# A change to a kernel

A Trainium2 kernel in Tile for eight cores. Each change is traced through the code before it is run; then its result is given, and at the end why.

## The inputs

From the reference program:

~~~python
kernel_name = 'mk_seq_preln_d1_jaxref_r8_e00280'
~~~

The reference program's inputs, by name, type and shape, before any split over the cores:

~~~text
L0_attn_x: bfloat16 [4, 1024, 128]
L0_attn_w_qkv: bfloat16 [128, 384]
L0_attn_b_qkv: bfloat16 [384]
L0_attn_w_out: bfloat16 [128, 128]
L0_attn_b_out: bfloat16 [128]
L0_attn_w1_rpe: bfloat16 [1, 32]
L0_attn_b1_rpe: bfloat16 [32]
L0_attn_w2_rpe: bfloat16 [32, 16]
L0_attn_b2_rpe: bfloat16 [16]
L0_ffn_router_w: bfloat16 [8, 128]
L0_ffn_w_gate: bfloat16 [8, 128, 256]
L0_ffn_w_up: bfloat16 [8, 128, 256]
L0_ffn_w_down: bfloat16 [8, 256, 128]
~~~

## The kernel

This version passes the check below.

~~~python
import contextlib
import numpy as np
import concourse.bass as bass
from concourse import mybir
F32 = mybir.dt.float32
BF16 = mybir.dt.bfloat16
U32 = mybir.dt.uint32
ACT = mybir.ActivationFunctionType
ALU = mybir.AluOpType
ET = mybir.EngineType
H = 16
TR = 896
NW = 640
def input_shard_spec():
    return {"L0_attn_x": (("core_a", "core_b"), None, None)}
def _bf16(a):
    import ml_dtypes
    return np.asarray(a, np.float32).astype(ml_dtypes.bfloat16)
def _consts(nc):
    def grp(off):
        r = np.concatenate([np.arange(NW) + off, np.arange(NW) + 512 + off]).astype(np.float32)
        rel = (np.sign(r) * np.log1p(np.abs(r))).astype(np.float32)
        return np.repeat(rel.reshape(2, 1, NW), 32, axis=1).reshape(64, NW)
    relc = np.concatenate([grp(-511), grp(-1023), grp(1)], axis=0)
    hm = np.zeros((128, 16), np.float32)
    for h in range(H):
        hm[8 * h : 8 * h + 8, h] = 1.0 / np.sqrt(8.0)
    pack = np.concatenate(
        [np.eye(128, dtype=np.float32), hm, np.tile(np.arange(8, dtype=np.float32), (128, 1))], axis=1
    )
    return (
        nc.inline_tensor(np.ascontiguousarray(relc), name="relc"),
        nc.inline_tensor(np.ascontiguousarray(pack), name="cpack"),
        nc.inline_tensor(_bf16(np.concatenate([np.eye(128), np.eye(128)[::-1]], axis=1)), name="identb"),
    )
def _rep(ap, n):
    return bass.AP(ap.tensor, ap.offset, [[0, n]] + [list(d) for d in ap.ap])
def kernel(tc, ins, outs):
    nc = tc.nc
    out = outs[0]
    x = ins["L0_attn_x"]
    relc_d, cpack_d, identb_d = _consts(nc)
    eg_d = [nc.dram_tensor("eg0", [32, NW], BF16), nc.dram_tensor("eg1", [32, NW], BF16)]
    with contextlib.ExitStack() as es:
        cst = es.enter_context(tc.tile_pool(name="cst", bufs=1))
        wk = es.enter_context(tc.tile_pool(name="wk", bufs=3))
        pp = es.enter_context(tc.tile_pool(name="pp", bufs=8))
        pq = es.enter_context(tc.tile_pool(name="pq", bufs=3))
        ps = es.enter_context(tc.tile_pool(name="ps", bufs=2, space=bass.MemoryType.PSUM))
        pm = es.enter_context(tc.tile_pool(name="pm", bufs=2, space=bass.MemoryType.PSUM))
        po = es.enter_context(tc.tile_pool(name="po", bufs=1, space=bass.MemoryType.PSUM))
        es.enter_context(tc.manual_schedule(engines={ET.PE, ET.Activation, ET.DVE, ET.Pool, ET.SP}))
        def psS(dtype=F32):
            return ps.tile([128, 1024 if dtype == F32 else 2048], dtype, tag="S", name="S")
        def psM(dtype=F32):
            return pm.tile([128, 512 if dtype == F32 else 1024], dtype, tag="M", name="M")
        def ct(shape, dtype, name):
            return cst.tile(shape, dtype, name=name)
        relo = ct([64, NW], F32, "relo")
        relt = ct([128, NW], F32, "relt")
        xt = ct([128, 8, 128], BF16, "xt")
        nc.sync.dma_start(out=relo[:], in_=relc_d[0:64, :])
        pid = nc.sync.partition_id()
        half = pid % 2
        t0 = half * 512
        nc.sync.dma_start(out=xt[:, 0, :], in_=x[0, bass.ds(t0, 128), :])
        nc.sync.dma_start(
            out=xt[:, 1:4, :], in_=x[0, bass.ds(t0 + 128, 384), :].rearrange("(n p) c -> p n c", p=128)
        )
        nc.sync.dma_start(
            out=xt[:, 4:8, :], in_=x[0, bass.ds(512 - t0, 512), :].rearrange("(n p) c -> p n c", p=128)
        )
        nc.sync.dma_start(out=relt[64:128, :], in_=relc_d[bass.ds(half * 64 + 64, 64), :])
        w1c = ct([128, 1], BF16, "w1c")
        b1c = ct([128, 1], BF16, "b1c")
        w2c = ct([128, 16], BF16, "w2c")
        b2c = ct([32, 1], BF16, "b2c")
        wqkv = ct([128, 384], BF16, "wqkv")
        identbj = ct([128, 256], BF16, "identb_s")
        bqk = ct([128, 3], BF16, "bqk")
        nc.scalar.dma_start(out=w1c[:], in_=_rep(ins["L0_attn_w1_rpe"].rearrange("o h -> h o"), 4))
        nc.scalar.dma_start(out=b1c[:], in_=_rep(ins["L0_attn_b1_rpe"].rearrange("(h o) -> h o", o=1), 4))
        warm = ct([1, 2], F32, "warm")
        warm2 = ct([1, 2], F32, "warm2")
        nc.vector.memset(warm[:], 0.5)
        nc.scalar.activation(out=warm2[:], in_=warm[:], func=ACT.Exp)
        nc.scalar.dma_start(out=wqkv[:], in_=ins["L0_attn_w_qkv"][:, :])
        nc.scalar.dma_start(out=identbj[:], in_=identb_d[:, :])
        nc.scalar.dma_start(out=bqk[:], in_=ins["L0_attn_b_qkv"].rearrange("(k p) -> p k", p=128))
        identb = identbj[:, 0:128]
        identj = identbj[:, 128:256]
        warmp = ct([1, 2], F32, "warmp")
        nc.gpsimd.tensor_tensor(out=warmp[:], in0=warm[:], in1=warm[:], op=ALU.pow)
        nc.gpsimd.dma_start(out=w2c[:], in_=_rep(ins["L0_attn_w2_rpe"][:, :], 4))
        nc.gpsimd.dma_start(out=b2c[:], in_=_rep(ins["L0_attn_b2_rpe"].rearrange("(h o) -> h o", o=1), 2))
        nhalf = ct([128, 8], F32, "nhalf")
        nc.vector.memset(nhalf[:], -0.5)
        ones1 = ct([1, 128], BF16, "ones1")
        nc.vector.memset(ones1[:], 1.0)
        w2b = ct([128, 2, 16], F32, "w2b")
        nc.vector.memset(w2b[:], 0.0)
        vaug = ct([128, 8, H, 9], BF16, "vaug")
        nc.vector.memset(vaug[:], 1.0)
        w1f = ct([128, 1], F32, "w1f")
        b1f = ct([128, 1], F32, "b1f")
        b2f = ct([32, 1], F32, "b2f")
        nc.vector.tensor_copy(out=w1f[:], in_=w1c[:])
        nc.vector.tensor_copy(out=b1f[:], in_=b1c[:])
        for c in range(4):
            s = slice(32 * c, 32 * c + 32)
            nc.vector.tensor_copy(out=w2b[s, c % 2, :], in_=w2c[s, :])
        nc.vector.tensor_copy(out=b2f[:], in_=b2c[:])
        hid = ct([128, NW], F32, "hid")
        egs = [ct([32, NW], BF16, "egs0"), ct([32, NW], BF16, "egs1")]
        tab = [ct([128, H, TR], BF16, "tab0"), ct([128, H, TR], BF16, "tab1")]
        def bias_hid(reg, rel):
            s = slice(64 * reg, 64 * reg + 64)
            nc.scalar.activation(out=hid[s, :], in_=rel, func=ACT.Relu, scale=w1f[s, :], bias=b1f[s, :])
        def bias_mm(reg):
            s = slice(64 * reg, 64 * reg + 64)
            f = psS()
            for a, b in ((0, 512), (512, NW)):
                nc.tensor.matmul(
                    out=f[0:32, a:b],
                    lhsT=w2b[s].rearrange("p a b -> p (a b)"),
                    rhs=hid[s, a:b],
                    start=True,
                    stop=True,
                )
            return f
        def bias_exp(reg, f):
            nc.scalar.activation(out=egs[reg][:], in_=f[0:32, 0:NW], func=ACT.Exp, bias=b2f[:])
            nc.sync.dma_start(out=eg_d[reg][:, :], in_=egs[reg][:])
        def table(reg, c0, c1):
            g = c0 // 512
            src = eg_d[reg][16 * g : 16 * g + 16, c0 - 512 * g : c1 - 512 * g]
            src = bass.AP(src.tensor, src.offset, [[1, 128]] + [list(d) for d in src.ap])
            nc.sync.dma_start(out=tab[reg][:, :, c0:c1], in_=src)
        st = ct([128, 8, 6], F32, "st")
        mv = ct([128, 8, 2], F32, "mv")
        ve = ct([128, 8], F32, "ve")
        rstd = ct([128, 8], F32, "rstd")
        xn = ct([128, 8, 128], BF16, "xn")
        xnT = ct([128, 1024], BF16, "xnT")
        def ln_stats(a, b):
            for n in range(a, b):
                nc.vector.bn_stats(out=st[:, n, :], in_=xt[:, n, :])
                nc.vector.bn_aggr(out=mv[:, n, :], in_=st[:, n, :])
            nc.vector.tensor_scalar(
                out=ve[:, a:b], in0=mv[:, a:b, 1], scalar1=1e-5, scalar2=None, op0=ALU.add
            )
            nc.gpsimd.tensor_tensor(out=rstd[:, a:b], in0=ve[:, a:b], in1=nhalf[:, a:b], op=ALU.pow)
        def ln_apply(a, b):
            for n in range(a, b):
                nc.vector.tensor_scalar(
                    out=xn[:, n, :],
                    in0=xt[:, n, :],
                    scalar1=mv[:, n, 0:1],
                    scalar2=rstd[:, n : n + 1],
                    op0=ALU.subtract,
                    op1=ALU.mult,
                )
        def ln_transpose(a, b):
            tp = psM(BF16)
            for n in range(a, b):
                nc.tensor.transpose(out=tp[:, 128 * (n - a) : 128 * (n - a) + 128], in_=xn[:, n, :], identity=identj)
            return tp
        KT = ct([128, 1024], BF16, "KT")
        qT = ct([128, 512], BF16, "qT")
        qexp = ct([128, 4, H, 128], BF16, "qexp")
        bf = ct([128, 1], F32, "bf")
        def mm_k(ps_, a, b):
            nc.tensor.matmul(out=ps_, lhsT=wqkv[:, 128:256], rhs=xnT[:, 128 * a : 128 * b], start=True, stop=True)
        def mm_q(ps_, a, b):
            nc.tensor.matmul(out=ps_, lhsT=wqkv[:, 0:128], rhs=xnT[:, 128 * a : 128 * b], start=True, stop=True)
        def mm_v(ps_, a, b):
            for n in range(a, b):
                nc.tensor.matmul(
                    out=ps_[:, 128 * (n - a) : 128 * (n - a) + 128],
                    lhsT=xnT[:, 128 * n : 128 * n + 128],
                    rhs=wqkv[:, 256:384],
                    start=True,
                    stop=True,
                )
        def ev_q(ps_, a, b):
            n = b - a
            nc.scalar.activation(
                out=qT[:, 128 * a : 128 * b].rearrange("p (n c) -> p n c", n=n),
                in_=ps_.rearrange("p (n c) -> p n c", n=n)[:, :, ::-1],
                func=ACT.Identity,
                bias=bf[:],
            )
        def ev_v(ps_, a, b):
            nc.scalar.copy(
                out=vaug[:, a:b, :, 0:8].rearrange("p n h d -> p (n h) d"),
                in_=ps_.rearrange("p (m d) -> p m d", d=8),
            )
        def q_mask(h, a, b):
            nc.vector.tensor_scalar(
                out=qexp[:, a:b, h, :],
                in0=qT[:, 128 * a : 128 * b].rearrange("p (n c) -> p n c", n=b - a),
                scalar1=hmask[:, h : h + 1],
                scalar2=None,
                op0=ALU.mult,
            )
        O_tiles = {}
        P_tiles = {}
        pend_mul, pend_av = [], []
        n_mul = [0]
        def kb_of(kp_, k):
            return (3, 7)[kp_ // 2] - 2 * (kp_ % 2) - k
        def unit_qk(qt, kp_, k, o):
            S = psS()
            kb = kb_of(kp_, k)
            for i in range(2):
                nc.tensor.matmul(
                    out=S[:, 512 * i : 512 * i + 512],
                    lhsT=KT[:, 128 * kb : 128 * kb + 128],
                    rhs=qexp[:, qt, 8 * o + 4 * i : 8 * o + 4 * i + 4, :],
                    start=True,
                    stop=True,
                )
            return S
        def unit_exp(qt, kp_, k, o, S):
            key = (qt, kp_, o)
            if key not in P_tiles:
                P_tiles[key] = [pp.tile([128, 2, 8, 128], BF16, tag="P", name="P"), 0]
            e = P_tiles[key]
            nc.scalar.activation(out=e[0][:, k], in_=S[:], func=ACT.Exp)
            e[1] += 1
            if e[1] == 2:
                pend_mul.append((key, P_tiles.pop(key)[0]))
        def do_mul():
            key, P = pend_mul.pop(0)
            qt, kp_, o = key
            P2 = pq.tile([128, 2, 8, 128], BF16, tag="P2", name="P2")
            c0 = 128 * (qt + 2 * (kp_ % 2))
            nc.vector.tensor_tensor(
                out=P2[:],
                in0=P[:],
                in1=tab[kp_ // 2][:, 8 * o : 8 * o + 8, c0 : c0 + 256].rearrange("p h (k c) -> p k h c", k=2),
                op=ALU.mult,
            )
            pend_av.append((key, P2))
        av_count = {}
        def do_av():
            (qt, kp_, o), P2 = pend_av.pop(0)
            if qt not in O_tiles:
                O_tiles[qt] = po.tile([128, H, 9], F32, tag="O", name="O")
                av_count[qt] = 0
            O = O_tiles[qt]
            for k in range(2):
                for hh in range(8):
                    h = 8 * o + hh
                    nc.tensor.matmul(
                        out=O[:, h, :],
                        lhsT=P2[:, k, hh, :],
                        rhs=vaug[:, kb_of(kp_, k), h, :],
                        start=(av_count[qt] == 0 and k == 0 and hh == 0),
                        stop=(av_count[qt] >= 6 and k == 1),
                        skip_group_check=True,
                    )
            av_count[qt] += 1
            if av_count[qt] == 8:
                gens.append(post(qt, post_norm(qt)))
        def post_norm(qt):
            O = O_tiles.pop(qt)
            rec = wk.tile([128, H], F32, name="rec")
            nc.vector.reciprocal(out=rec[:], in_=O[:, :, 8])
            on = wk.tile([128, H, 8], BF16, name="on")
            nc.vector.tensor_tensor(
                out=on[:],
                in0=O[:, :, 0:8],
                in1=rec[:].rearrange("p (h o) -> p h o", o=1).to_broadcast([128, H, 8]),
                op=ALU.mult,
            )
            return on
        def post(qt, on):
            t1 = psM(BF16)
            nc.tensor.transpose(out=t1[:, 0:128], in_=on[:].rearrange("p h d -> p (h d)"), identity=identb)
            yield
            onT = wk.tile([128, 128], BF16, name="onT")
            nc.vector.tensor_copy(out=onT[:], in_=t1[:, 0:128])
            yield
            yp = psM()
            nc.tensor.matmul(out=yp[:, 0:128], lhsT=onT[:], rhs=wout[:], start=True, stop=False)
            nc.tensor.matmul(out=yp[:, 0:128], lhsT=ones1[:], rhs=brow2[:, 0, :], start=False, stop=False)
            nc.tensor.matmul(out=yp[:, 0:128], lhsT=ones1[:], rhs=brow2[:, 1, :], start=False, stop=True)
            yield
            x2 = wk.tile([128, 128], F32, name="x2")
            nc.vector.tensor_tensor(out=x2[:], in0=yp[:, 0:128], in1=xt[:, qt, :], op=ALU.add)
            st2 = wk.tile([128, 6], F32, name="st2")
            mv2 = wk.tile([128, 2], F32, name="mv2")
            nc.vector.bn_stats(out=st2[:], in_=x2[:])
            nc.vector.bn_aggr(out=mv2[:], in_=st2[:])
            rs2 = wk.tile([128, 1], F32, name="rs2")
            ve2 = wk.tile([128, 1], F32, name="ve2")
            nc.gpsimd.tensor_scalar(out=ve2[:], in0=mv2[:, 1:2], scalar1=1e-5, scalar2=None, op0=ALU.add)
            nc.gpsimd.tensor_tensor(out=rs2[:], in0=ve2[:], in1=nhalf[:, 0:1], op=ALU.pow)
            yield
            yield
            xn2 = wk.tile([128, 128], F32, name="xn2")
            nc.vector.tensor_scalar(
                out=xn2[:], in0=x2[:], scalar1=mv2[:, 0:1], scalar2=rs2[:], op0=ALU.subtract, op1=ALU.mult
            )
            yield
            t2 = psM()
            nc.tensor.transpose(out=t2[:, 0:128], in_=xn2[:], identity=identf)
            yield
            xTf = wk.tile([128, 128], F32, name="xTf")
            xTb = wk.tile([128, 128], BF16, name="xTb")
            nc.vector.tensor_copy(out=xTf[:], in_=t2[:, 0:128])
            nc.gpsimd.tensor_copy(out=xTb[:], in_=xTf[:])
            yield
            lp = psM()
            nc.tensor.matmul(out=lp[:, 0:8], lhsT=xTf[:], rhs=rwf[:], start=True, stop=True)
            yield
            lg = wk.tile([128, 8], F32, name="lg")
            nc.vector.tensor_copy(out=lg[:], in_=lp[:, 0:8])
            mx = wk.tile([128, 8], F32, name="mx")
            ix = wk.tile([128, 8], U32, name="ix")
            nc.vector.max(out=mx[:], in_=lg[:])
            nc.vector.max_index(out=ix[:], in_max=mx[:], in_values=lg[:])
            yield
            th2 = wk.tile([128, 2], F32, name="th2")
            nc.scalar.activation(out=th2[:], in_=mx[:, 0:2], func=ACT.Tanh, scale=0.5)
            ixf = wk.tile([128, 2], F32, name="ixf")
            nc.gpsimd.tensor_copy(out=ixf[:], in_=ix[:, 0:2])
            yield
            yield
            sg = wk.tile([128, 2], F32, name="sg")
            sm = wk.tile([128, 1], F32, name="sm")
            nc.vector.tensor_scalar(
                out=sg[:], in0=th2[:], scalar1=1.0, scalar2=2e-10, op0=ALU.add, op1=ALU.add, accum_out=sm[:]
            )
            nc.vector.reciprocal(out=sm[:], in_=sm[:])
            ve = nc.gpsimd if qt < 3 else nc.vector
            ve.tensor_scalar(out=sg[:], in0=sg[:], scalar1=sm[:], scalar2=0.5, op0=ALU.mult, op1=ALU.mult)
            e0 = wk.tile([128, 8], F32, name="e0")
            e1 = wk.tile([128, 8], F32, name="e1")
            ge = wk.tile([128, 8], BF16, name="ge")
            ve.tensor_scalar(
                out=e0[:], in0=iota8, scalar1=ixf[:, 0:1], scalar2=sg[:, 0:1], op0=ALU.is_equal, op1=ALU.mult
            )
            ve.tensor_scalar(
                out=e1[:], in0=iota8, scalar1=ixf[:, 1:2], scalar2=sg[:, 1:2], op0=ALU.is_equal, op1=ALU.mult
            )
            ve.tensor_tensor(out=ge[:], in0=e0[:], in1=e1[:], op=ALU.add)
            yield
            if qt < 3:
                yield
            yield
            xg = wk.tile([128, 8, 128], BF16, name="xg")
            gbs = []
            for half_ in range(2):
                gb = psM()
                gbs.append(gb)
                for i in range(4):
                    e = 4 * half_ + i
                    nc.tensor.matmul(
                        out=gb[:, 128 * i : 128 * i + 128],
                        lhsT=ge[:, e : e + 1].to_broadcast([128, 128]),
                        rhs=identb,
                        start=True,
                        stop=True,
                    )
            yield
            for half_ in range(2):
                nc.vector.tensor_tensor(
                    out=xg[:, 4 * half_ : 4 * half_ + 4, :],
                    in0=gbs[half_][:].rearrange("p (e t) -> p e t", e=4),
                    in1=xTb[:].rearrange("p (o t) -> p o t", o=1).to_broadcast([128, 4, 128]),
                    op=ALU.mult,
                )
            yield
            Y = po.tile([128, 128], F32, tag="Y", name="Y")
            gus, ths, hts = {}, {}, {}
            for j in range(10):
                if j - 1 in gus:
                    gu, th = gus.pop(j - 1), ths.pop(j - 1)
                    ag = wk.tile([128, 256], BF16, name="ag")
                    nc.vector.scalar_tensor_tensor(
                        out=ag[:], in0=th[:], scalar=1.0, in1=gu[:, 0:256], op0=ALU.add, op1=ALU.mult
                    )
                    hT = wk.tile([128, 2, 128], BF16, name="hT")
                    nc.vector.tensor_tensor(
                        out=hT[:].rearrange("p a t -> p (a t)"), in0=ag[:], in1=gu[:, 256:512], op=ALU.mult
                    )
                    hts[j - 1] = hT
                if j < 8:
                    gu = psM()
                    for k in range(2):
                        nc.tensor.matmul(
                            out=gu[:, 128 * k : 128 * k + 128],
                            lhsT=wg[:, j, 128 * k : 128 * k + 128],
                            rhs=xTb[:],
                            start=True,
                            stop=True,
                        )
                    for k in range(2):
                        nc.tensor.matmul(
                            out=gu[:, 256 + 128 * k : 256 + 128 * k + 128],
                            lhsT=wu[:, j, 128 * k : 128 * k + 128],
                            rhs=xg[:, j, :],
                            start=True,
                            stop=True,
                        )
                    th = wk.tile([128, 256], BF16, name="th")
                    nc.scalar.activation(out=th[:], in_=gu[:, 0:256], func=ACT.Tanh, scale=0.5)
                    gus[j], ths[j] = gu, th
                yield
                for e in list(hts) if j >= 9 else [j - 2]:
                    if e not in hts:
                        continue
                    hT = hts.pop(e)
                    for k in range(2):
                        nc.tensor.matmul(
                            out=Y[:],
                            lhsT=hT[:, k, :],
                            rhs=wd[:, e, k, :],
                            start=(e == 0 and k == 0),
                            stop=(e == 7 and k == 1),
                        )
                yield
            nc.vector.tensor_tensor(out=yall[:, qt, :], in0=Y[:], in1=x2[:], op=ALU.add)
            yield
        bias_hid(0, relo[:])
        ln_stats(0, 1)
        ln_stats(1, 4)
        cpack = ct([128, 152], F32, "cpack_s")
        nc.gpsimd.dma_start(out=cpack[:], in_=cpack_d[:, :])
        identf = cpack[:, 0:128]
        hmask = cpack[:, 128:144]
        iota8 = cpack[:, 144:152]
        f0 = bias_mm(0)
        bias_exp(0, f0)
        table(0, 256, 512)
        table(0, 0, 256)
        ln_apply(0, 1)
        tpa = ln_transpose(0, 1)
        nc.vector.tensor_copy(out=bf[:], in_=bqk[:, 0:1])
        nc.vector.tensor_copy(out=xnT[:, 0:128], in_=tpa[:, 0:128])
        qa = psM()
        mm_q(qa[:, 0:128], 0, 1)
        mm_k(qa[:, 128:256], 0, 1)
        mm_v(qa[:, 256:384], 0, 1)
        ev_q(qa[:, 0:128], 0, 1)
        nc.scalar.copy(out=KT[:, 0:128], in_=qa[:, 128:256])
        ln_apply(1, 4)
        ev_v(qa[:, 256:384], 0, 1)
        tpb = ln_transpose(1, 4)
        for h in range(8):
            q_mask(h, 0, 1)
        nc.vector.tensor_copy(out=xnT[:, 128:512], in_=tpb[:, 0:384])
        u_order = [(0, 1, 1, 0), (0, 1, 1, 1), (0, 1, 0, 0), (0, 1, 0, 1)]
        for qt in range(4):
            for kp_ in (1, 0, 2, 3) if qt == 0 else range(4):
                for o in range(2):
                    for k in range(2):
                        if (qt, kp_, k, o) not in u_order:
                            u_order.append((qt, kp_, k, o))
        wout = ct([128, 128], BF16, "wout")
        bout = ct([1, 128], BF16, "bout")
        rwb = ct([128, 8], BF16, "rwb")
        wg = ct([128, 8, 256], BF16, "wg")
        wu = ct([128, 8, 256], BF16, "wu")
        wd = ct([128, 8, 2, 128], BF16, "wd")
        brow = ct([1, 128], F32, "brow")
        brow2 = ct([1, 2, 128], BF16, "brow2")
        rwf = ct([128, 8], F32, "rwf")
        def prologue_rest():
            kb_ = psM()
            mm_k(kb_[:, 0:384], 1, 4)
            for h in range(8, 16):
                q_mask(h, 0, 1)
            nc.vector.tensor_copy(out=KT[:, 128:512], in_=kb_[:, 0:384])
            yield
            vb = psM()
            mm_v(vb[:, 0:384], 1, 4)
            ln_stats(4, 8)
            ev_v(vb[:, 0:384], 1, 4)
            nc.gpsimd.dma_start(out=wout[:], in_=ins["L0_attn_w_out"][:, :])
            yield
            bias_hid(1, relt[64:128, :])
            qb = psM()
            mm_q(qb[:, 0:384], 1, 4)
            ev_q(qb[:, 0:384], 1, 4)
            ln_apply(4, 8)
            yield
            tpc = ln_transpose(4, 8)
            nc.vector.tensor_copy(out=xnT[:, 512:1024], in_=tpc[:, 0:512])
            yield
            f1 = bias_mm(1)
            bias_exp(1, f1)
            table(1, 256, 512)
            table(1, 0, 256)
            nc.gpsimd.dma_start(out=bout[:], in_=ins["L0_attn_b_out"].rearrange("(o c) -> o c", o=1))
            nc.gpsimd.dma_start(out=rwb[:], in_=ins["L0_ffn_router_w"].rearrange("e d -> d e"))
            yield
            kc = psM()
            mm_k(kc[:], 4, 8)
            nc.vector.tensor_copy(out=KT[:, 512:1024], in_=kc[:])
            vc = psM()
            mm_v(vc[:], 4, 8)
            ev_v(vc[:], 4, 8)
            nc.sync.dma_start(out=wg[:], in_=ins["L0_ffn_w_gate"].rearrange("e d h -> d e h"))
            nc.sync.dma_start(out=wu[:], in_=ins["L0_ffn_w_up"].rearrange("e d h -> d e h"))
            nc.sync.dma_start(out=wd[:], in_=ins["L0_ffn_w_down"].rearrange("e (k p) d -> p e k d", p=128))
            for r in range(2):
                table(r, 512, 640)
            for r in range(2):
                table(r, 640, 768)
            for r in range(2):
                table(r, 768, 896)
            yield
            br = psM()
            nc.tensor.matmul(out=br[0:1, 0:128], lhsT=bqk[:, 2:3], rhs=wout[:], start=True, stop=False)
            nc.tensor.matmul(out=br[0:1, 0:128], lhsT=ones1[:, 0:1], rhs=bout[:], start=False, stop=True)
            nc.vector.tensor_copy(out=brow[:], in_=br[0:1, 0:128])
            nc.vector.tensor_copy(out=brow2[:, 0, :], in_=brow[:])
            nc.vector.tensor_tensor(out=brow2[:, 1, :], in0=brow[:], in1=brow2[:, 0, :], op=ALU.subtract)
            nc.vector.tensor_copy(out=rwf[:], in_=rwb[:])
            yield
            for h in range(16):
                q_mask(h, 1, 4)
                if h % 4 == 3:
                    yield
        yall = ct([128, 4, 128], BF16, "yall")
        gens = []
        def step():
            for g_ in list(gens):
                try:
                    next(g_)
                except StopIteration:
                    gens.remove(g_)
        N = len(u_order)
        pro = prologue_rest()
        S_next = unit_qk(*u_order[0])
        for n in range(N):
            next(pro, None)
            unit_exp(*u_order[n], S_next)
            step()
            if n + 1 < N:
                S_next = unit_qk(*u_order[n + 1])
            if pend_mul and n >= 8 and (len(pend_mul) > 1 or n % 2 == 0):
                do_mul()
            if len(pend_av) > 1:
                do_av()
            step()
        while pend_mul:
            do_mul()
            step()
        while pend_av:
            do_av()
        while gens:
            step()
        every = cst.tile([128, 8, 512], BF16, name="every")
        with tc.collective(replica_groups=[list(range(8))], shared_outs=[every[:]], sems=1) as cc:
            (recv,) = cc.sems
            inc = cc.remote_dma_broadcast_einops(
                every[:], yall[:].rearrange("p n c -> p (n c)"), remote_sem=recv, repeat="R p f -> S p R f"
            )
            cc.wait_inc(recv, inc, acquire=[every[:]])
        of = out.rearrange("b t c -> (b t) c").rearrange("(r q p) c -> p r q c", r=8, p=128)
        nc.sync.dma_start(out=of[:, 0:4], in_=every[:, 0:4, :].rearrange("p r (q c) -> p r q c", q=4))
        nc.scalar.dma_start(out=of[:, 4:8], in_=every[:, 4:8, :].rearrange("p r (q c) -> p r q c", q=4))
~~~

## The check

Each version is built for the chip and then run in the instruction-level simulator with its race detector on. The run must end, and the outputs must be finite and agree with the reference within bounds. A version can fail by a data race, a semaphore race, a deadlock, NaN or inf, wrong values, a read of memory that it has not written, or a refusal by the build. The simulator fills memory that was never written with NaN and refuses most reads of bytes that still belong to an earlier tile. Tile gives a tile its slot at its first write; tiles of one tag take their slots in the order in which the code first writes them, while other ready work may be reordered; a deadlock over slots is found when the kernel is built.

## Change 1, to the kernel above

~~~diff
--- before.py
+++ after.py
@@ -45,7 +45,7 @@
         cst = es.enter_context(tc.tile_pool(name="cst", bufs=1))
         wk = es.enter_context(tc.tile_pool(name="wk", bufs=3))
         pp = es.enter_context(tc.tile_pool(name="pp", bufs=8))
-        pq = es.enter_context(tc.tile_pool(name="pq", bufs=3))
+        pq = es.enter_context(tc.tile_pool(name="pq", bufs=4))
         ps = es.enter_context(tc.tile_pool(name="ps", bufs=2, space=bass.MemoryType.PSUM))
         pm = es.enter_context(tc.tile_pool(name="pm", bufs=2, space=bass.MemoryType.PSUM))
         po = es.enter_context(tc.tile_pool(name="po", bufs=1, space=bass.MemoryType.PSUM))
@@ -104,12 +104,20 @@
         w1f = ct([128, 1], F32, "w1f")
         b1f = ct([128, 1], F32, "b1f")
         b2f = ct([32, 1], F32, "b2f")
+        w2h = ct([128, 2, 16], BF16, "w2h")
+        cpack = ct([128, 152], F32, "cpack_s")
+        nc.gpsimd.dma_start(out=cpack[:], in_=cpack_d[:, :])
+        identf = cpack[:, 0:128]
+        hmask = cpack[:, 128:144]
+        iota8 = cpack[:, 144:152]
         nc.vector.tensor_copy(out=w1f[:], in_=w1c[:])
         nc.vector.tensor_copy(out=b1f[:], in_=b1c[:])
-        for c in range(4):
-            s = slice(32 * c, 32 * c + 32)
-            nc.vector.tensor_copy(out=w2b[s, c % 2, :], in_=w2c[s, :])
-        nc.vector.tensor_copy(out=b2f[:], in_=b2c[:])
+        def rpe_weights():
+            for c in range(4):
+                s = slice(32 * c, 32 * c + 32)
+                nc.vector.tensor_copy(out=w2b[s, c % 2, :], in_=w2c[s, :])
+            nc.vector.tensor_copy(out=b2f[:], in_=b2c[:])
+            nc.gpsimd.tensor_copy(out=w2h[:], in_=w2b[:])
         hid = ct([128, NW], F32, "hid")
         egs = [ct([32, NW], BF16, "egs0"), ct([32, NW], BF16, "egs1")]
         tab = [ct([128, H, TR], BF16, "tab0"), ct([128, H, TR], BF16, "tab1")]
@@ -128,8 +136,27 @@
                     stop=True,
                 )
             return f
-        def bias_exp(reg, f):
-            nc.scalar.activation(out=egs[reg][:], in_=f[0:32, 0:NW], func=ACT.Exp, bias=b2f[:])
+        hhi = ct([128, NW], BF16, "hhi")
+        hlo = ct([128, NW], BF16, "hlo")
+        def bias_split():
+            s = slice(64, 128)
+            nc.gpsimd.tensor_copy(out=hhi[s, :], in_=hid[s, :])
+            nc.gpsimd.tensor_tensor(out=hlo[s, :], in0=hid[s, :], in1=hhi[s, :], op=ALU.subtract)
+        def bias_mm_split(a, b):
+            s = slice(64, 128)
+            f = psM()
+            for i, hh in enumerate((hhi, hlo)):
+                nc.tensor.matmul(
+                    out=f[0:32, 0 : b - a],
+                    lhsT=w2h[s].rearrange("p a b -> p (a b)"),
+                    rhs=hh[s, a:b],
+                    start=(i == 0),
+                    stop=(i == 1),
+                )
+            return f
+        def bias_exp(reg, f, a=0, b=NW):
+            nc.scalar.activation(out=egs[reg][:, a:b], in_=f[0:32, 0 : b - a], func=ACT.Exp, bias=b2f[:])
+        def bias_out(reg):
             nc.sync.dma_start(out=eg_d[reg][:, :], in_=egs[reg][:])
         def table(reg, c0, c1):
             g = c0 // 512
@@ -142,10 +169,10 @@
         rstd = ct([128, 8], F32, "rstd")
         xn = ct([128, 8, 128], BF16, "xn")
         xnT = ct([128, 1024], BF16, "xnT")
-        def ln_stats(a, b):
-            for n in range(a, b):
-                nc.vector.bn_stats(out=st[:, n, :], in_=xt[:, n, :])
-                nc.vector.bn_aggr(out=mv[:, n, :], in_=st[:, n, :])
+        def ln_bn(n):
+            nc.vector.bn_stats(out=st[:, n, :], in_=xt[:, n, :])
+            nc.vector.bn_aggr(out=mv[:, n, :], in_=st[:, n, :])
+        def ln_rstd(a, b):
             nc.vector.tensor_scalar(
                 out=ve[:, a:b], in0=mv[:, a:b, 1], scalar1=1e-5, scalar2=None, op0=ALU.add
             )
@@ -167,7 +194,7 @@
             return tp
         KT = ct([128, 1024], BF16, "KT")
         qT = ct([128, 512], BF16, "qT")
-        qexp = ct([128, 4, H, 128], BF16, "qexp")
+        qexp = ct([128, H, 4, 128], BF16, "qexp")
         bf = ct([128, 1], F32, "bf")
         def mm_k(ps_, a, b):
             nc.tensor.matmul(out=ps_, lhsT=wqkv[:, 128:256], rhs=xnT[:, 128 * a : 128 * b], start=True, stop=True)
@@ -195,14 +222,13 @@
                 out=vaug[:, a:b, :, 0:8].rearrange("p n h d -> p (n h) d"),
                 in_=ps_.rearrange("p (m d) -> p m d", d=8),
             )
-        def q_mask(h, a, b):
-            nc.vector.tensor_scalar(
-                out=qexp[:, a:b, h, :],
-                in0=qT[:, 128 * a : 128 * b].rearrange("p (n c) -> p n c", n=b - a),
-                scalar1=hmask[:, h : h + 1],
-                scalar2=None,
-                op0=ALU.mult,
-            )
+        def q_mask(h, a, b, eng=None):
+            o_ = qexp[:, h, a:b, :].rearrange("p n c -> p (n c)")
+            i_ = qT[:, 128 * a : 128 * b]
+            if eng is nc.scalar:
+                nc.scalar.activation(out=o_, in_=i_, func=ACT.Copy, scale=hmask[:, h : h + 1])
+            else:
+                nc.vector.tensor_scalar(out=o_, in0=i_, scalar1=hmask[:, h : h + 1], scalar2=None, op0=ALU.mult)
         O_tiles = {}
         P_tiles = {}
         pend_mul, pend_av = [], []
@@ -216,7 +242,7 @@
                 nc.tensor.matmul(
                     out=S[:, 512 * i : 512 * i + 512],
                     lhsT=KT[:, 128 * kb : 128 * kb + 128],
-                    rhs=qexp[:, qt, 8 * o + 4 * i : 8 * o + 4 * i + 4, :],
+                    rhs=qexp[:, 8 * o + 4 * i : 8 * o + 4 * i + 4, qt, :],
                     start=True,
                     stop=True,
                 )
@@ -425,31 +451,37 @@
             nc.vector.tensor_tensor(out=yall[:, qt, :], in0=Y[:], in1=x2[:], op=ALU.add)
             yield
         bias_hid(0, relo[:])
-        ln_stats(0, 1)
-        ln_stats(1, 4)
-        cpack = ct([128, 152], F32, "cpack_s")
-        nc.gpsimd.dma_start(out=cpack[:], in_=cpack_d[:, :])
-        identf = cpack[:, 0:128]
-        hmask = cpack[:, 128:144]
-        iota8 = cpack[:, 144:152]
-        f0 = bias_mm(0)
-        bias_exp(0, f0)
-        table(0, 256, 512)
-        table(0, 0, 256)
+        ln_bn(0)
+        ln_rstd(0, 1)
+        rpe_weights()
+        ln_bn(1)
         ln_apply(0, 1)
         tpa = ln_transpose(0, 1)
         nc.vector.tensor_copy(out=bf[:], in_=bqk[:, 0:1])
         nc.vector.tensor_copy(out=xnT[:, 0:128], in_=tpa[:, 0:128])
+        bias_hid(1, relt[64:128, :])
+        ln_bn(2)
+        ln_bn(3)
+        ln_rstd(1, 4)
+        bias_split()
         qa = psM()
         mm_q(qa[:, 0:128], 0, 1)
         mm_k(qa[:, 128:256], 0, 1)
         mm_v(qa[:, 256:384], 0, 1)
+        f0 = bias_mm(0)
         ev_q(qa[:, 0:128], 0, 1)
         nc.scalar.copy(out=KT[:, 0:128], in_=qa[:, 128:256])
+        for h in range(4):
+            q_mask(h, 0, 1)
+            q_mask(4 + h, 0, 1, nc.scalar)
+        ev_v(qa[:, 256:384], 0, 1)
         ln_apply(1, 4)
-        ev_v(qa[:, 256:384], 0, 1)
         tpb = ln_transpose(1, 4)
-        for h in range(8):
+        bias_exp(0, f0)
+        bias_out(0)
+        table(0, 256, 512)
+        table(0, 0, 256)
+        for h in range(8, 12):
             q_mask(h, 0, 1)
         nc.vector.tensor_copy(out=xnT[:, 128:512], in_=tpb[:, 0:384])
         u_order = [(0, 1, 1, 0), (0, 1, 1, 1), (0, 1, 0, 0), (0, 1, 0, 1)]
@@ -469,45 +501,50 @@
         brow2 = ct([1, 2, 128], BF16, "brow2")
         rwf = ct([128, 8], F32, "rwf")
         def prologue_rest():
+            for h in range(12, 16):
+                q_mask(h, 0, 1)
+            yield
             kb_ = psM()
             mm_k(kb_[:, 0:384], 1, 4)
-            for h in range(8, 16):
-                q_mask(h, 0, 1)
             nc.vector.tensor_copy(out=KT[:, 128:512], in_=kb_[:, 0:384])
+            for n in range(4, 8):
+                ln_bn(n)
+            ln_rstd(4, 8)
             yield
             vb = psM()
             mm_v(vb[:, 0:384], 1, 4)
-            ln_stats(4, 8)
+            nc.gpsimd.dma_start(out=wout[:], in_=ins["L0_attn_w_out"][:, :])
             ev_v(vb[:, 0:384], 1, 4)
-            nc.gpsimd.dma_start(out=wout[:], in_=ins["L0_attn_w_out"][:, :])
-            yield
-            bias_hid(1, relt[64:128, :])
             qb = psM()
             mm_q(qb[:, 0:384], 1, 4)
+            ln_apply(4, 8)
+            yield
+            tpc = ln_transpose(4, 8)
             ev_q(qb[:, 0:384], 1, 4)
-            ln_apply(4, 8)
-            yield
-            tpc = ln_transpose(4, 8)
             nc.vector.tensor_copy(out=xnT[:, 512:1024], in_=tpc[:, 0:512])
-            yield
-            f1 = bias_mm(1)
-            bias_exp(1, f1)
-            table(1, 256, 512)
-            table(1, 0, 256)
-            nc.gpsimd.dma_start(out=bout[:], in_=ins["L0_attn_b_out"].rearrange("(o c) -> o c", o=1))
-            nc.gpsimd.dma_start(out=rwb[:], in_=ins["L0_ffn_router_w"].rearrange("e d -> d e"))
             yield
             kc = psM()
             mm_k(kc[:], 4, 8)
             nc.vector.tensor_copy(out=KT[:, 512:1024], in_=kc[:])
+            nc.gpsimd.dma_start(out=bout[:], in_=ins["L0_attn_b_out"].rearrange("(o c) -> o c", o=1))
+            nc.gpsimd.dma_start(out=rwb[:], in_=ins["L0_ffn_router_w"].rearrange("e d -> d e"))
             vc = psM()
             mm_v(vc[:], 4, 8)
+            yield
             ev_v(vc[:], 4, 8)
+            f1 = bias_mm_split(0, 512)
+            f2 = bias_mm_split(512, NW)
+            yield
+            bias_exp(1, f1, 0, 512)
+            bias_exp(1, f2, 512, NW)
+            bias_out(1)
+            table(1, 0, 256)
+            table(1, 256, 512)
             nc.sync.dma_start(out=wg[:], in_=ins["L0_ffn_w_gate"].rearrange("e d h -> d e h"))
             nc.sync.dma_start(out=wu[:], in_=ins["L0_ffn_w_up"].rearrange("e d h -> d e h"))
-            nc.sync.dma_start(out=wd[:], in_=ins["L0_ffn_w_down"].rearrange("e (k p) d -> p e k d", p=128))
             for r in range(2):
                 table(r, 512, 640)
+            nc.sync.dma_start(out=wd[:], in_=ins["L0_ffn_w_down"].rearrange("e (k p) d -> p e k d", p=128))
             for r in range(2):
                 table(r, 640, 768)
             for r in range(2):
@@ -517,13 +554,13 @@
             nc.tensor.matmul(out=br[0:1, 0:128], lhsT=bqk[:, 2:3], rhs=wout[:], start=True, stop=False)
             nc.tensor.matmul(out=br[0:1, 0:128], lhsT=ones1[:, 0:1], rhs=bout[:], start=False, stop=True)
             nc.vector.tensor_copy(out=brow[:], in_=br[0:1, 0:128])
-            nc.vector.tensor_copy(out=brow2[:, 0, :], in_=brow[:])
-            nc.vector.tensor_tensor(out=brow2[:, 1, :], in0=brow[:], in1=brow2[:, 0, :], op=ALU.subtract)
-            nc.vector.tensor_copy(out=rwf[:], in_=rwb[:])
+            nc.gpsimd.tensor_copy(out=brow2[:, 0, :], in_=brow[:])
+            nc.gpsimd.tensor_tensor(out=brow2[:, 1, :], in0=brow[:], in1=brow2[:, 0, :], op=ALU.subtract)
+            nc.gpsimd.tensor_copy(out=rwf[:], in_=rwb[:])
             yield
             for h in range(16):
                 q_mask(h, 1, 4)
-                if h % 4 == 3:
+                if h % 2 == 1:
                     yield
         yall = ct([128, 4, 128], BF16, "yall")
         gens = []
@@ -542,9 +579,9 @@
             step()
             if n + 1 < N:
                 S_next = unit_qk(*u_order[n + 1])
-            if pend_mul and n >= 8 and (len(pend_mul) > 1 or n % 2 == 0):
+            if pend_mul and n >= 6 and (n % 3 < 2 if n < 22 else n % 2 == 0):
                 do_mul()
-            if len(pend_av) > 1:
+            if len(pend_av) > (2 if n < 24 else 1):
                 do_av()
             step()
         while pend_mul:
~~~

### Trace

1. Hunks in order.
 - `pq` goes from 3 to 4 slots of tag P2.
 - `cpack` and its views move up; `rpe_weights()` wraps the w2b and b2f copies and adds `w2h` (BF16).
 - `hhi`/`hlo`, `bias_split` (Pool) and `bias_mm_split` (tag M) are new; `bias_exp` takes a column range; `bias_out` issues the DMA.
 - `ln_stats` splits into `ln_bn` and `ln_rstd`.
 - `qexp` becomes [128, H, 4, 128]; `q_mask` is flattened, with an optional ScalarE form; the `rhs` in `unit_qk` is re-indexed.
 - The prologue is reordered; `bias_hid(1)` moves early.
 - `prologue_rest` is re-cut; brow2 and rwf move to Pool; q_mask yields every 2 heads.
 - The main loop has new conditions for `do_mul` and `do_av`.

2. Space. P2 adds 2·8·128·2 = 4096 B, `hhi` and `hlo` 1280 B each, `w2h` 64 B. The big tiles are tab 57344, qexp 16384, pp 32768, pq 16384, expert weights 12288, every 8192. With the rest of cst (about 30 KB) and wk (about 20 KB), the sum is near 193 KB against about 208 KiB (212,992 B). The margin is well above 5 KiB. PSUM: S uses 2×2 banks, M 2, O and Y 1 each: still 8.

3. New names and their writers. `w2b` is memset whole, then `rpe_weights()` fills its four quadrants, then Pool copies it to `w2h`; this precedes `bias_mm(0)` and `bias_mm_split`. `b2f` is written there too, before `bias_exp(0, f0)`. `hid[64:128]` is written by `bias_hid(1, relt[64:128, :])` from a relt DMA issued at the top, and `bias_split` follows. `hhi` and `hlo` are written only on 64:128, and only `hh[s, a:b]` with s = 64:128 is read. No unwritten partition is reached. No `ln_stats` call remains.

4. Does the split lose values? w2c is BF16, so `w2h` is exact. hid ≈ hhi + hlo keeps about 16 mantissa bits; both products accumulate in fp32 with `start=(i == 0)`, `stop=(i == 1)`, in one bank, with nothing between. The error is far below that of the BF16 `egs`. f1 covers 512 fp32 columns, exactly one bank; f2 covers 128. `bias_exp(1, f2, 512, NW)` reads f[0:32, 0:128] into egs 512:640, which is right. For reg 0, a=0 and b=640 give the old range.

5. Is `activation(func=ACT.Copy, scale=hmask[:, h:h+1])` legal? The operand is an SBUF fp32 [128,1] pointer, and no bias is given. The Trainium skill's ScalarE table page says bias and scale work as immediates or per-partition pointers whichever table is read, though it also mentions separate operand handling for the Copy id 128 without details. No printed line refuses a pointer scale; this is the residual risk. Numerically it computes scale·in, the same product as the VectorE form.

6. qexp indexing. The write `qexp[:, h, a:b, :]` is contiguous over n and c. The read `qexp[:, 8o+4i : +4, qt, :]` has shape [128,4,128], step 512 elements between heads, 512 columns. It matches S[:, 512i : 512i+512] in head order, as before.

7. Are heads and keys written before each unit? Unit 0 is o=0, kb=3-2-1=0, emitted after heads 0..7 are masked and KT[0:128] copied. Trip n=0: heads 12..15 are masked (8..11 earlier), then unit 1 (o=1) is emitted. n=1: KT 128:512 is written, then unit 2 with kb=1. n=4: KT 512:1024; unit 8 (kb 7) is emitted at n=7. Pairs of heads for qt 1..3 run at n=8..15; unit 16 (qt=1) is emitted at n=15 after heads 14, 15. Closed.

8. M tag in write order: tpa, qa, tpb, kb_, vb, qb, tpc, kc, vc, f1, f2, br. With two slots, each has one at the latest once all up to the one two earlier are released: for tpb that is the xnT copy of tpa; for kb_ ev_q, the KT copy and ev_v of qa; for vb the copy of tpb; for qb the KT copy of kb_; for tpc ev_v of vb; for kc `ev_q` of qb, emitted just before; for vc the copy of tpc; for f1 the KT copy of kc; for f2 `ev_v(vc[:], 4, 8)`, emitted before it; for br the exp of f1. Every releaser precedes its taker in program order, so in-order engines form no cycle. For S: f0 is released by `bias_exp(0, f0)` before unit 1 needs its slot.

9. Cross-engine waits in the early part. VectorE's q_mask waits ev_q, which waits qa on PE; PE had only tpa before it, fed by `ln_apply(0, 1)`. f0 sits on PE before tpb and needs w2b and hid, already issued. tpb waits `ln_apply(1, 4)`, which needs the Pool pow placed before bias_split. No loop.

10. Main loop counts. Keys complete at n=2, 3, 5, 7, 9, ... Muls fall at 6, 7, 9, 10, 12, 13, 15, 16, 18, 19, 21, 24, 26... P tiles are first written at 0, 1, 4, 6, 8, ...; at n=6 four are live, below 8. Avs fall at 9, 10, 12, 13, 15, 16, 18, 19, then 21, 24, 25, 26, 28... Live P2 never exceeds 3, of 4 slots. At n=24 the pending list goes 3 to 2, at n=25 to 1.

11. Do muls read filled tables? kp=1 reads tab0 256:512 and kp=0 reads 0:256, both issued before the loop. tab1 tables are issued at n=6 after `bias_out(1)`; the first kp=2 key completes at n=9. Later columns are also issued at n=6. vaug blocks 4..7 are written at n=5, before the first av at n=9.

12. post(0) starts after the 8th av, at n=19 instead of 18. The prologue ended by n=16, so wout, brow2 and rwf are written. post(1) starts with the 16th av at n=34, so the offset is 30 steps rather than 32. Could that jam tag M? post(0) step 31 runs beside post(1) step 1: gu6 and t1 are live. Step 32 emits hT6, freeing gu6, then gu7; then onT frees t1. Step 33 runs beside yp, which takes t1's slot. Step 34 frees gu7 and x2 frees yp. Never three live. x2 and other wk tiles have 3 slots; Y is next written long after step 38. O is read by `post_norm` at once.

13. Pool work: brow, brow2, rwb and rwf are SBUF; br is read from PSUM by VectorE only. hid, hhi and hlo are SBUF. No PSUM operand reaches Pool. Chained Pool instructions stay on their own partitions, and Tile supplies the waits.

14. Weighing. No fault is found. The riskiest new access is f2 taking vc's M slot with the early `bias_mm_split`; `ev_v(vc[:], 4, 8)` emitted before it closes that. A lesser doubt is the ScalarE Copy with a pointer scale. The forecast is a pass.

Verdict before the run: it passes the check (chance of passing: 88 in 100).

### Result

The version passed the check.

## Why change 1 passed

A near version read memory that it had not written, or went out of bounds:

~~~text
concourse.bass_interp.WorkerFailure: Worker process crashed during simulation: 1 (exit code 1), 2 (exit code 1), 3 (exit code 1), 4 (exit code 1), 5 (exit code 1), 6 (exit code 1), 7 (exit code 1), 8 (exit code 1)
Worker 1 raised RuntimeError: Attempt to read data for sbuf tensor qexp_178 (id: 43) accessed memory that's uninitialized
(The other workers' errors are in this exception's `raised`, and on stderr.)
~~~

From that version to this one:

~~~diff
--- before.py
+++ after.py
@@ -502,9 +502,9 @@
         rwf = ct([128, 8], F32, "rwf")
         def prologue_rest():
+            for h in range(12, 16):
+                q_mask(h, 0, 1)
             yield
             kb_ = psM()
             mm_k(kb_[:, 0:384], 1, 4)
-            for h in range(12, 16):
-                q_mask(h, 0, 1)
             nc.vector.tensor_copy(out=KT[:, 128:512], in_=kb_[:, 0:384])
             for n in range(4, 8):
~~~

The easiest place to break is the second unit. `u_order[1]` is `(0, 1, 1, 1)`, so o=1, and its two matmuls read `qexp[:, 8 * o + 4 * i : 8 * o + 4 * i + 4, qt, :]` at qt=0: heads 8..11, then 12..15. They are emitted in trip n=0 by `S_next = unit_qk(*u_order[n + 1])`.

Before the loop the change masks only heads 0..7 and `for h in range(8, 12):`. Heads 12..15 come from `for h in range(12, 16):` inside `prologue_rest`. That loop stands before the generator's first `yield`, so `next(pro, None)` at the top of trip 0 emits it ahead of unit 1.

In the near version the first `yield` comes before that loop. Trip 0's `next` then emits nothing, and the four masks are emitted in trip 1, after unit 1's matmuls. Tile orders a read only behind writes already traced, so the read meets unwritten bytes. The message names `qexp_178` as uninitialized but gives no instruction; likely it is unit 1's second matmul, on heads 12..15.

The deciding rule comes from the code's emission order, and the message shows the result of breaking it. The kernel before the change masked `range(8, 16)` ahead of its first `yield`.

The trace in hindsight. The forecast was right. Step 7 decided it: "Trip n=0: heads 12..15 are masked (8..11 earlier), then unit 1 (o=1) is emitted" is the very order the near version breaks. Step 14 named f2's M slot as the riskiest access instead; the near run shows qexp's masks as the demonstrated break.

The mul trips (6, 7, 9, 10, 12, ...), the av trips (eighth at n=19, sixteenth at n=34), the offset of 30 steps and the M order recount the same.

Step 5 left the `ACT.Copy` pointer scale open. The pass settles that the build and the simulator accept it with values inside the bounds; on a chip it is not run.

To carry over. When masks or other writes move into a generator that is stepped once per trip, count which `next` emits each write and compare it with the trip that emits the first reader. A `yield` placed one statement too early can put the reader first.
